# A change to a kernel

A Trainium2 kernel in Tile for eight cores. Each change is traced through the code before it is run; then its result is given, and at the end why.

## The inputs

From the reference program:

~~~python
kernel_name = 'mk_adaln_d1_jaxref_r4_572efa'
~~~

The reference program's inputs, by name, type and shape, before any split over the cores:

~~~text
L0_attn_x: bfloat16 [2, 2048, 256]
L0_attn_Wq: bfloat16 [256, 256]
L0_attn_bq: bfloat16 [256]
L0_attn_Wk: bfloat16 [256, 256]
L0_attn_bk: bfloat16 [256]
L0_attn_Wv: bfloat16 [256, 256]
L0_attn_bv: bfloat16 [256]
L0_attn_Wo: bfloat16 [256, 256]
L0_attn_bo: bfloat16 [256]
L0_ffn_w1: bfloat16 [8, 256, 128]
L0_ffn_b1: bfloat16 [8, 128]
L0_ffn_w2: bfloat16 [8, 128, 256]
L0_ffn_b2: bfloat16 [8, 256]
L0_ffn_centroids: bfloat16 [8, 256]
L0_ffn_w_route: bfloat16 [8, 256]
L0_c: bfloat16 [2, 256]
L0_wmod: bfloat16 [256, 1536]
~~~

## The kernel

This version passes the check below.

~~~python
from concourse import mybir, bass
from concourse.mybir import AxisListType, EngineType
from concourse.replica_groups import get_cc_xor_peer_info
F32 = mybir.dt.float32
BF = mybir.dt.bfloat16
A = mybir.AluOpType
ACT = mybir.ActivationFunctionType
def input_shard_spec():
    return {
        "L0_attn_x": ("core_a", ("core_b", "hbm"), None),
        "L0_c": ("core_a", None),
    }
def kernel(tc, ins, outs):
    nc = tc.nc
    V, S, P, T, SP = nc.vector, nc.scalar, nc.gpsimd, nc.tensor, nc.sync
    out = outs[0]
    groups = [list(range(8))]
    pid = nc.vector.partition_id()
    r0 = nc.vector.snap((pid // 4) * 4)
    order = tc.manual_schedule(engines={EngineType.PE, EngineType.DVE, EngineType.Activation, EngineType.SP})
    with (
        tc.sbuf_pool(name="k", bufs=1) as k,
        tc.sbuf_pool(name="w", bufs=2) as w,
        tc.psum_pool(name="ps", bufs=1) as ps,
    ):
        y = k.tile([128, 4, 256], BF, name="y")
        every = [k.tile([128, 8, 256], BF, name=f"every{t}") for t in range(4)]
        with order:
            x = k.tile([128, 4, 256], BF, name="x")
            xv = ins["L0_attn_x"][0, :, :].rearrange("(p t) e -> p t e", t=4)
            rowc = k.tile([2, 128], BF, name="rowc")
            rows = k.tile([12, 128], BF, name="rows")
            wm = k.tile([128, 2, 1536], BF, name="wm")
            wmv = ins["L0_wmod"][:, :].rearrange("(k p) n -> p k n", p=128)
            wk = k.tile([128, 2, 256], BF, name="wk")
            wv = k.tile([128, 2, 256], BF, name="wv")
            wq = k.tile([128, 2, 256], BF, name="wq")
            wo = k.tile([128, 2, 256], BF, name="wo")
            brow = k.tile([128, 512], BF, name="brow")
            w1 = k.tile([128, 8, 2, 128], BF, name="w1")
            w2 = k.tile([128, 8, 256], BF, name="w2")
            b2 = k.tile([128, 256], BF, name="b2")
            cen = k.tile([8, 256], BF, name="cen")
            wr = k.tile([8, 256], BF, name="wr")
            def wnat(n):
                return ins[n][:, :].rearrange("(c p) i -> p c i", p=128)
            def halves(n):
                return ins[n][:].rearrange("(k p) -> k p", p=128)
            dma = SP.dma_start
            dma(out=x[:, 0:2, :], in_=xv[:, 0:2, :])
            dma(out=x[:, 2:4, :], in_=xv[:, 2:4, :])
            dma(out=rowc[:], in_=ins["L0_c"][:, :].rearrange("b (k p) -> (b k) p", p=128))
            dma(out=wk[:], in_=wnat("L0_attn_Wk"))
            dma(out=wv[:], in_=wnat("L0_attn_Wv"))
            dma(out=wm[:, :, 0:512], in_=wmv[:, :, 0:512])
            P.memset(brow[:], 0.0)
            dma(out=brow[0:1, 0:256], in_=ins["L0_attn_bk"][:].unsqueeze(0))
            dma(out=brow[0:1, 256:512], in_=ins["L0_attn_bv"][:].unsqueeze(0))
            dma(out=wq[:], in_=wnat("L0_attn_Wq"))
            dma(out=rows[0:2, :], in_=halves("L0_attn_bq"))
            dma(out=rows[2:4, :], in_=halves("L0_attn_bo"))
            dma(out=rows[4:12, :], in_=ins["L0_ffn_b1"][:, :])
            dma(out=wm[:, :, 512:1536], in_=wmv[:, :, 512:1536])
            dma(out=wo[:], in_=wnat("L0_attn_Wo"))
            dma(out=cen[:], in_=ins["L0_ffn_centroids"][:, :])
            dma(out=wr[:], in_=ins["L0_ffn_w_route"][:, :])
            P.memset(b2[:], 0.0)
            dma(out=w2[:], in_=ins["L0_ffn_w2"][:, :, :].rearrange("e h d -> h e d"))
            dma(out=b2[0:8, :], in_=ins["L0_ffn_b2"][:, :])
            dma(out=w1[:], in_=ins["L0_ffn_w1"][:, :, :].rearrange("e (p k) h -> p e k h", k=2))
            dum = k.tile([128, 512], BF, name="dum")
            V.memset(dum[:], 0.0)
            ones = k.tile([128, 128], BF, name="ones")
            V.memset(ones[:], 1.0)
            warm = k.tile([128, 1], F32, name="warm")
            S.activation(warm[:], ones[:, 0:1], ACT.Exp)
            ident = k.tile([128, 128], BF, name="ident")
            P.memset(ident[:], 0.0)
            P.affine_select(out=ident[:], in_=ident[:], compare_op=A.not_equal, fill=1.0, base=0,
                            pattern=[[-1, 128]], channel_multiplier=1)
            mhalf = k.tile([128, 4], F32, name="mhalf")
            P.memset(mhalf[:], -0.5)
            mask = k.tile([128, 8, 16], F32, name="mask")
            P.memset(mask[:], 1.0)
            P.affine_select(out=mask[:], in_=mask[:], compare_op=A.is_ge, fill=0.0, base=0,
                            pattern=[[-16, 8], [0, 16]], channel_multiplier=1)
            P.affine_select(out=mask[:], in_=mask[:], compare_op=A.is_ge, fill=0.0, base=15,
                            pattern=[[16, 8], [0, 16]], channel_multiplier=-1)
            gpad = k.tile([128, 4, 128], BF, name="gpad")
            P.memset(gpad[:], 0.0)
            def dummies(n):
                d = ps.tile([128, 512], F32, tag="m", bufs=2, name="d")
                for _ in range(n):
                    T.matmul(d[:], dum[:, 0:128], dum[:], start=True, stop=True)
            dummies(9)
            def ln_stats(src, nt, nm):
                st = w.tile([128, nt, 6], F32, name="st" + nm)
                mv = w.tile([128, nt, 2], F32, name="mv" + nm)
                for i in range(nt):
                    V.bn_stats(st[:, i, :], src[:, i, :])
                for i in range(nt):
                    V.bn_aggr(mv[:, i, :], st[:, i, :])
                ve = w.tile([128, nt], F32, name="ve" + nm)
                V.tensor_scalar(ve[:], mv[:, :, 1], 1e-5, None, op0=A.add)
                rs = w.tile([128, nt], F32, name="rs" + nm)
                P.tensor_tensor(rs[:], ve[:], mhalf[:, 0:nt], op=A.pow)
                return mv, rs
            def norm(dst, src, mv, rs, i):
                V.tensor_scalar(dst[:, i, :], src[:, i, :], mv[:, i, 0:1], rs[:, i:i + 1], op0=A.subtract, op1=A.mult)
            ln = [ln_stats(x[:, 0:2, :], 2, "a")]
            cTp = ps.tile([128, 2], BF, tag="m", bufs=2, name="cTp")
            T.transpose(cTp[:], rowc[:], ident[0:2, 0:2])
            cT = k.tile([128, 2], F32, name="cT")
            V.tensor_copy(cT[:], cTp[:])
            th = k.tile([128, 2], F32, name="th")
            S.activation(th[:], cT[:], ACT.Tanh, scale=0.5)
            ln.append(ln_stats(x[:, 2:4, :], 2, "a"))
            s2 = k.tile([128, 2], F32, name="s2")
            V.scalar_tensor_tensor(s2[:], th[:], 1.0, cT[:], op0=A.add, op1=A.mult)
            shl = k.tile([128, 2, 2], BF, name="shl")
            V.tensor_copy(shl[:, :, 0], s2[:])
            V.tensor_tensor(shl[:, :, 1], s2[:], shl[:, :, 0], op=A.subtract)
            wkvT = k.tile([128, 2, 512], BF, name="wkvT")
            tp = ps.tile([128, 2, 512], BF, tag="acc", bufs=2, name="tpkv")
            for i, wt in enumerate((wk, wv)):
                for c in range(2):
                    for kk in range(2):
                        T.transpose(tp[:, kk, i * 256 + c * 128:i * 256 + c * 128 + 128], wt[:, c, kk * 128:kk * 128 + 128], ident[:])
                dummies(2)
            S.copy(wkvT[:, 1], tp[:, 1])
            S.copy(wkvT[:, 0], tp[:, 0])
            def mod_cols(chunks, nm, step=1):
                n = len(chunks) * 2
                mp = ps.tile([128, n, 2], F32, tag="m", bufs=2, name="mp" + nm)
                for j in range(n):
                    base = chunks[j // 2] * 256
                    cols = slice(base + (j % 2) * 128, base + (j % 2) * 128 + 128) if step == 1 else slice(base + j % 2, base + 256, 2)
                    for kk in range(2):
                        T.matmul(mp[:, j, :], wm[:, kk, cols], shl[:, kk, :], start=(kk == 0), stop=(kk == 1))
                mt = k.tile([128, n], F32, name="mt" + nm)
                V.tensor_reduce(mt[:], mp[:], axis=AxisListType.X, op=A.add)
                return mt
            hT = k.tile([128, 2, 512], BF, name="hT")
            xps = []
            aff1 = k.tile([128, 4], F32, name="aff1")
            for h in range(2):
                mv, rs = ln[h]
                xn = w.tile([128, 2, 256], BF, name="xn")
                for i in range(2):
                    norm(xn, x[:, 2 * h:2 * h + 2, :], mv, rs, i)
                if h == 0:
                    m_a = mod_cols((0, 1), "a")
                    V.tensor_scalar(aff1[:, 0:2], m_a[:, 0:2], 0.5, None, op0=A.mult)
                    V.tensor_scalar(aff1[:, 2:4], m_a[:, 2:4], 0.5, 1.0, op0=A.mult, op1=A.add)
                xp = ps.tile([128, 2, 256], BF, tag="tp", bufs=2, name="xp")
                for kk in range(2):
                    for i in range(2):
                        T.transpose(xp[:, kk, i * 128:i * 128 + 128], xn[:, i, kk * 128:kk * 128 + 128], ident[:])
                if h == 0:
                    dummies(2)
                sl = slice(h * 256, h * 256 + 256)
                S.activation(hT[:, 1, sl], xp[:, 1], ACT.Identity, bias=aff1[:, 1:2], scale=aff1[:, 3:4])
                V.tensor_scalar(hT[:, 0, sl], xp[:, 0], aff1[:, 2:3], aff1[:, 0:1], op0=A.mult, op1=A.add)
            sel = k.tile([128, 128], BF, name="sel")
            P.memset(sel[:], 0.0)
            P.memset(sel[0:1, :], 1.0)
            kvp = ps.tile([128, 258], F32, tag="m", bufs=2, name="kvp")
            Vt = k.tile([128, 4, 256], BF, name="Vt")
            Rt = k.tile([128, 4, 256], BF, name="Rt")
            Et = k.tile([128, 4, 256], BF, name="Et")
            def state(t):
                for src in (Rt, Et):
                    for g in range(2):
                        gs = slice(g * 128, g * 128 + 128)
                        T.matmul(kvp[:, gs], Vt[:, t, gs], src[:, t, gs], start=(t == 0 and g == 0 and src is Rt), stop=False, skip_group_check=True)
                    for g in range(2):
                        gs = slice(g * 128, g * 128 + 128)
                        T.matmul(kvp[:, 256 + g:257 + g], src[:, t, gs], ones[:, 0:1], start=False, stop=(t == 3 and src is Et), skip_group_check=True)
            for t in range(4):
                kv = ps.tile([128, 512], F32, tag="big", bufs=2, name="kv")
                T.matmul(kv[:], sel[:], brow[:], start=True, stop=False)
                for kk in range(2):
                    T.matmul(kv[:], hT[:, kk, t * 128:t * 128 + 128], wkvT[:, kk, :], start=False, stop=(kk == 1))
                if t > 0:
                    state(t - 1)
                em = w.tile([128, 256], BF, name="em")
                V.tensor_scalar(em[:], kv[:, 0:256], 0.0, None, op0=A.min)
                S.activation(Rt[:, t, :], kv[:, 0:256], ACT.Relu)
                S.activation(Et[:, t, :], em[:], ACT.Exp)
                V.tensor_copy(Vt[:, t, :], kv[:, 256:512])
            state(3)
            st = k.tile([128, 66], BF, name="kvst")
            for q in range(4):
                qs = slice(q * 32, q * 32 + 32)
                o = st[qs, 0:64].rearrange("p (g d) -> p g d", g=2)
                i_ = kvp[qs, 0:256].rearrange("p (g d) -> p g d", g=2)[:, :, q * 32:q * 32 + 32]
                if q == 3:
                    S.copy(o, i_)
                else:
                    V.tensor_copy(o, i_)
            S.copy(st[:, 64:66], kvp[:, 256:258])
            allst = k.tile([128, 8, 66], BF, name="allst")
        with tc.collective(replica_groups=groups, shared_outs=[allst[:]], sems=1) as cc:
            (recv,) = cc.sems
            inc = cc.remote_dma_broadcast_einops(allst[:], st[:], remote_sem=recv, repeat="R p f -> S p R f")
            cc.wait_inc(recv, inc, acquire=[allst[:]])
        with tc.manual_schedule(engines={EngineType.PE, EngineType.DVE, EngineType.Activation}):
            rowT = ps.tile([128, 12], BF, tag="m", bufs=2, name="rowT")
            T.transpose(rowT[:], rows[:], ident[0:12, 0:12])
            rcol = k.tile([128, 12], F32, name="rcol")
            V.tensor_copy(rcol[:], rowT[:])
            nbq = k.tile([128, 2], F32, name="nbq")
            V.tensor_scalar(nbq[:], rcol[:, 0:2], -1.0, None, op0=A.mult)
            bq1 = k.tile([128, 2], F32, name="bq1")
            V.tensor_scalar(bq1[:], rcol[:, 0:2], 1.0, None, op0=A.add)
            wqT = k.tile([128, 2, 256], BF, name="wqT")
            tpq = ps.tile([128, 2, 256], BF, tag="tp", bufs=2, name="tpq")
            for c in range(2):
                for kk in range(2):
                    T.transpose(tpq[:, kk, c * 128:c * 128 + 128], wq[:, c, kk * 128:kk * 128 + 128], ident[:])
            V.tensor_copy(wqT[:], tpq[:])
            QT = k.tile([128, 2, 512], BF, name="QT")
            for c in range(2):
                qp = ps.tile([128, 512], F32, tag="acc", bufs=2, name="qp")
                for kk in range(2):
                    T.matmul(qp[:], wqT[:, kk, c * 128:c * 128 + 128], hT[:, kk, :], start=(kk == 0), stop=(kk == 1))
                e = w.tile([128, 512], BF, name="eq")
                S.activation(e[:], qp[:], ACT.Relu, scale=-1.0, bias=nbq[:, c:c + 1])
                S.activation(e[:], e[:], ACT.Exp, scale=-1.0)
                V.scalar_tensor_tensor(QT[:, c, :], qp[:], bq1[:, c:c + 1], e[:], op0=A.add, op1=A.max)
            m_g = mod_cols((2,), "g")
            sgc = k.tile([128, 2], F32, name="sgc")
            gac = k.tile([128, 2], F32, name="gac")
            V.tensor_scalar(sgc[:], m_g[:], 0.0, 0.5, op0=A.is_ge, op1=A.subtract)
            V.scalar_tensor_tensor(gac[:], sgc[:], 2.0, m_g[:], op0=A.mult, op1=A.mult)
            V.scalar_tensor_tensor(gac[:], gac[:], 0.5, sgc[:], op0=A.max, op1=A.mult)
            wos = k.tile([128, 2, 256], BF, name="wos")
            for c in range(2):
                V.tensor_scalar(wos[:, c, :], wo[:, c, :], gac[:, c:c + 1], None, op0=A.mult)
            gboc = k.tile([128, 2], F32, name="gboc")
            V.tensor_tensor(gboc[:], rcol[:, 2:4], gac[:], op=A.mult)
            dbo = k.tile([128, 2, 128], BF, name="dbo")
            for c in range(2):
                V.tensor_scalar(dbo[:, c, :], ident[:], gboc[:, c:c + 1], None, op0=A.mult)
            woT = k.tile([128, 2, 256], BF, name="woT")
            tpo = ps.tile([128, 2, 256], BF, tag="tp", bufs=2, name="tpo")
            for c in range(2):
                for kk in range(2):
                    T.transpose(tpo[:, kk, c * 128:c * 128 + 128], wos[:, c, kk * 128:kk * 128 + 128], ident[:])
            S.copy(woT[:], tpo[:])
            acc = []
            for h in range(2):
                ac = ps.tile([128, 2, 256], F32, tag="acc", bufs=2, name=f"acc{h}")
                acc.append(ac)
                for i in range(2):
                    T.matmul(ac[:, i, :], ident[:], x[:, 2 * h + i, :], start=(i == 0), stop=False, skip_group_check=True)
                    for c in range(2):
                        T.matmul(ac[:, i, c * 128:c * 128 + 128], ones[:], dbo[:, c, :], start=False, stop=False, skip_group_check=True)
            ksb = k.tile([128, 2, 8], BF, name="ksb")
            kss = k.tile([128, 2], F32, name="kss")
            V.tensor_reduce(kss[:], allst[:, bass.ds(r0, 4), 64:66].rearrange("p r f -> p f r"), axis=AxisListType.X, op=A.add)
            V.tensor_tensor(ksb[:], kss[:].unsqueeze(2).to_broadcast([128, 2, 8]),
                            mask[:, :, 0].unsqueeze(1).to_broadcast([128, 2, 8]), op=A.mult)
            dps = []
            for h in range(2):
                dp = ps.tile([128, 2, 16], F32, tag="m", bufs=2, name="dp")
                dps.append(dp)
                for i in range(2):
                    t = 2 * h + i
                    for g in range(2):
                        T.matmul(dp[:, i, g * 8:g * 8 + 8], QT[:, g, t * 128:t * 128 + 128], ksb[:, g, :], start=True, stop=True)
            kvs = k.tile([128, 2, 32], F32, name="kvs")
            V.tensor_reduce(kvs[:].rearrange("p g d -> p (g d)"), allst[:, bass.ds(r0, 4), 0:64].rearrange("p r f -> p f r"), axis=AxisListType.X, op=A.add)
            kvb = k.tile([128, 2, 4, 32], BF, name="kvb")
            m32 = mask[:].rearrange("p (q a) d -> p q (a d)", a=2)
            for g in range(2):
                V.tensor_tensor(kvb[:, g], kvs[:, g].unsqueeze(1).to_broadcast([128, 4, 32]), m32, op=A.mult)
            mp = ps.tile([128, 2, 256], F32, tag="big", bufs=2, name="mprod")
            for g in range(2):
                T.matmul(mp[:, g, :], kvb[:, g].rearrange("p q d -> p (q d)"), woT[:, g, :], start=True, stop=True)
            M = k.tile([128, 2, 256], BF, name="M")
            S.copy(M[:], mp[:])
            zps = []
            for h in range(2):
                de = w.tile([128, 2, 16], F32, name="de")
                V.tensor_scalar(de[:], dps[h][:], 1e-6, None, op0=A.add)
                dr = w.tile([128, 2, 16], F32, name="dr")
                V.reciprocal(dr[:], de[:])
                Z = w.tile([128, 2, 16, 16], BF, name="Z")
                V.tensor_copy(Z[:, 0], dr[:, 0].unsqueeze(2).to_broadcast([128, 16, 16]))
                S.copy(Z[:, 1], dr[:, 1].unsqueeze(2).to_broadcast([128, 16, 16]))
                zp = ps.tile([128, 2, 256], F32, tag="big", bufs=2, name="zp")
                zps.append(zp)
                for i in range(2):
                    for g in range(2):
                        T.matmul(zp[:, g, i * 128:i * 128 + 128], Z[:, i, g * 8:g * 8 + 8].rearrange("p h d -> p (h d)"), ident[:], start=True, stop=True)
            S.activation(warm[:], QT[:, 1, 0:1], ACT.Gelu)
            for h in range(2):
                qz = w.tile([128, 2, 256], BF, name="qz")
                V.tensor_tensor(qz[:], zps[h][:], QT[:, :, h * 256:h * 256 + 256], op=A.mult)
                for i in range(2):
                    for g in range(2):
                        T.matmul(acc[h][:, i, :], qz[:, g, i * 128:i * 128 + 128], M[:, g, :], start=False, stop=False, skip_group_check=True)
            m_b = mod_cols((3, 4), "b", step=2)
            aff2 = k.tile([128, 4], F32, name="aff2")
            V.tensor_scalar(aff2[:, 0:2], m_b[:, 0:2], 0.5, None, op0=A.mult)
            V.tensor_scalar(aff2[:, 2:4], m_b[:, 2:4], 0.5, 1.0, op0=A.mult, op1=A.add)
            gbp = ps.tile([128, 256], F32, tag="m", bufs=2, name="gbp")
            n = 0
            for kk in range(2):
                for hl in range(2):
                    T.matmul(gbp[:], shl[:, kk, hl:hl + 1].to_broadcast([128, 128]), wm[:, kk, 1280:1536], start=(n == 0), stop=(n == 3))
                    n += 1
            sg = k.tile([128, 256], F32, name="sg")
            gb = k.tile([128, 256], F32, name="gb")
            V.tensor_scalar(sg[:], gbp[:], 0.0, 0.5, op0=A.is_ge, op1=A.subtract)
            V.scalar_tensor_tensor(gb[:], sg[:], 2.0, gbp[:], op0=A.mult, op1=A.mult)
            V.scalar_tensor_tensor(gb[:], gb[:], 0.5, sg[:], op0=A.max, op1=A.mult)
            w2g = k.tile([128, 8, 256], BF, name="w2g")
            for e in range(8):
                P.tensor_tensor(w2g[:, e, :], w2[:, e, :], gb[:], op=A.mult)
            b2g = k.tile([128, 256], BF, name="b2g")
            P.tensor_tensor(b2g[:], b2[:], gb[:], op=A.mult)
            csq = k.tile([8, 256], F32, name="csq")
            css = k.tile([8, 1], F32, name="css")
            S.activation(csq[:], cen[:], ACT.Square, accum_out=css[:])
            V.tensor_scalar(css[:], css[:], 1e-24, None, op0=A.max)
            crn = k.tile([8, 1], F32, name="crn")
            P.tensor_tensor(crn[:], css[:], mhalf[0:8, 0:1], op=A.pow)
            cn = k.tile([8, 256], BF, name="cn")
            h2T = k.tile([128, 2, 512], BF, name="h2T")
            rT = k.tile([128, 2, 16], BF, name="rT")
            tpr = ps.tile([128, 2, 16], BF, tag="m", bufs=2, name="tpr")
            def ln2(h):
                mv, rs = ln_stats(acc[h], 2, "b")
                return mv, rs
            def ln2b(h, mv, rs):
                nmr = w.tile([128, 1], F32, name="nmr")
                V.scalar_tensor_tensor(nmr[:], mv[:, 1, 0:1], -1.0, rs[:, 1:2], op0=A.mult, op1=A.mult)
                xn = w.tile([128, 2, 256], BF, name="xn2")
                norm(xn, acc[h], mv, rs, 0)
                S.activation(xn[:, 1, :], acc[h][:, 1, :], ACT.Identity, bias=nmr[:], scale=rs[:, 1:2])
                xp = ps.tile([128, 2, 256], BF, tag="tp", bufs=2, name="xp2")
                for kk in range(2):
                    for i in range(2):
                        T.transpose(xp[:, kk, i * 128:i * 128 + 128], xn[:, i, kk:256:2], ident[:])
                sl = slice(h * 256, h * 256 + 256)
                S.activation(h2T[:, 1, sl], xp[:, 1], ACT.Identity, bias=aff2[:, 1:2], scale=aff2[:, 3:4])
                V.tensor_scalar(h2T[:, 0, sl], xp[:, 0], aff2[:, 2:3], aff2[:, 0:1], op0=A.mult, op1=A.add)
            def up(h, e, ges):
                sl = slice(h * 256, h * 256 + 256)
                hp = ps.tile([128, 256], F32, tag="tp", bufs=2, name="hp")
                for kk in range(2):
                    T.matmul(hp[:], w1[:, e, kk, :], h2T[:, kk, sl], start=(kk == 0), stop=(kk == 1))
                ge = w.tile([128, 256], BF, name="ge", bufs=16)
                S.activation(ge[:], hp[:], ACT.Gelu, bias=rcol[:, 4 + e:5 + e])
                ges.append(ge)
            def route1(h):
                sl = slice(h * 256, h * 256 + 256)
                sq = w.tile([128, 2, 256], BF, name="sq")
                V.tensor_tensor(sq[:], h2T[:, :, sl], h2T[:, :, sl], op=A.mult)
                lp = ps.tile([128, 2, 17], F32, tag="m", bufs=2, name="lp")
                for i in range(2):
                    t = 2 * h + i
                    for kk in range(2):
                        T.matmul(lp[:, i, 0:16], h2T[:, kk, t * 128:t * 128 + 128], rT[:, kk, :], start=(kk == 0), stop=(kk == 1))
                    for kk in range(2):
                        T.matmul(lp[:, i, 16:17], sq[:, kk, i * 128:i * 128 + 128], ones[:, 0:1], start=(kk == 0), stop=(kk == 1))
                ss = w.tile([128, 2], F32, name="ss")
                V.tensor_scalar(ss[:], lp[:, :, 16], 1e-24, None, op0=A.max)
                rn = w.tile([128, 2], F32, name="rn")
                P.tensor_tensor(rn[:], ss[:], mhalf[:, 0:2], op=A.pow)
                return lp, rn
            def route2(h, lp, rn):
                L = w.tile([128, 2, 8], F32, name="L")
                V.tensor_tensor(L[:], lp[:, :, 8:16], rn[:].unsqueeze(2).to_broadcast([128, 2, 8]), op=A.mult)
                V.tensor_tensor(L[:], lp[:, :, 0:8], L[:], op=A.add)
                m8 = w.tile([128, 2, 8], F32, name="m8")
                for i in range(2):
                    V.max(m8[:, i, :], L[:, i, :])
                mid = w.tile([128, 2], F32, name="mid")
                V.tensor_tensor(mid[:], m8[:, :, 0], m8[:, :, 1], op=A.add)
                mk = w.tile([128, 2, 8], F32, name="mk")
                V.tensor_tensor(mk[:], L[:], m8[:, :, 1:2].to_broadcast([128, 2, 8]), op=A.is_ge)
                dd = w.tile([128, 2, 8], F32, name="dd")
                V.scalar_tensor_tensor(dd[:], mid[:].unsqueeze(2).to_broadcast([128, 2, 8]), -0.5, L[:], op0=A.mult, op1=A.add)
                gt = w.tile([128, 2, 8], F32, name="gt")
                S.activation(gt[:], dd[:], ACT.Tanh)
                return gt, mk
            def route3(h, gt, mk):
                gu = w.tile([128, 2, 8], F32, name="gu")
                V.scalar_tensor_tensor(gu[:], gt[:], 1.0, mk[:], op0=A.add, op1=A.mult)
                gs_ = w.tile([128, 2], F32, name="gsum")
                V.tensor_reduce(gs_[:], gu[:], axis=AxisListType.X, op=A.add)
                gr = w.tile([128, 2], F32, name="gr")
                V.reciprocal(gr[:], gs_[:])
                V.tensor_tensor(gpad[:, 2 * h:2 * h + 2, 0:8], gu[:], gr[:].unsqueeze(2).to_broadcast([128, 2, 8]), op=A.mult)
            def gbias(h):
                gTp = ps.tile([128, 2, 128], BF, tag="m", bufs=2, name="gTp")
                for i in range(2):
                    T.transpose(gTp[:, i, :], gpad[:, 2 * h + i, :], ident[:])
                gT = w.tile([128, 2, 128], BF, name="gT")
                V.tensor_copy(gT[:], gTp[:])
                return gT
            def gate(h, e, ges):
                gp = ps.tile([128, 256], F32, tag="big", bufs=2, name="gp")
                for i in range(2):
                    T.matmul(gp[:, i * 128:i * 128 + 128], gpad[:, 2 * h + i, e:e + 1].to_broadcast([128, 128]), ident[:], start=True, stop=True)
                hg = w.tile([128, 256], BF, name="hg", bufs=4)
                V.tensor_tensor(hg[:], gp[:], ges[e][:], op=A.mult)
                return hg
            def down(h, e, hg):
                for i in range(2):
                    T.matmul(acc[h][:, i, :], hg[:, i * 128:i * 128 + 128], w2g[:, e, :], start=False, stop=False, skip_group_check=True)
            def downb(h, gT):
                for i in range(2):
                    T.matmul(acc[h][:, i, :], gT[:, i, :], b2g[:], start=False, stop=(i == 1), skip_group_check=True)
            a0 = ln2(0)
            a1 = ln2(1)
            ln2b(0, *a0)
            V.tensor_scalar(cn[:], cen[:], crn[:], None, op0=A.mult)
            for kk in range(2):
                T.transpose(tpr[:, kk, 0:8], wr[:, kk:256:2], ident[0:8, 0:8])
                T.transpose(tpr[:, kk, 8:16], cn[:, kk:256:2], ident[0:8, 0:8])
            V.tensor_copy(rT[:], tpr[:])
            ge0, ge1 = [], []
            up(0, 0, ge0)
            r_0 = route1(0)
            up(0, 1, ge0)
            ln2b(1, *a1)
            up(0, 2, ge0)
            g_0 = route2(0, *r_0)
            up(0, 3, ge0)
            r_1 = route1(1)
            route3(0, *g_0)
            up(0, 4, ge0)
            gT0 = gbias(0)
            g_1 = route2(1, *r_1)
            route3(1, *g_1)
            up(0, 5, ge0)
            hg = [gate(0, 0, ge0), gate(0, 1, ge0)]
            up(0, 6, ge0)
            up(0, 7, ge0)
            for e in range(8):
                down(0, e, hg[e])
                if e < 6:
                    hg.append(gate(0, e + 2, ge0))
                if e < 6:
                    up(1, e, ge1)
            downb(0, gT0)
            gT1 = gbias(1)
            for i in range(2):
                (V.tensor_copy if i == 0 else S.copy)(y[:, i, :], acc[0][:, i, :])
            hg = [gate(1, 0, ge1), gate(1, 1, ge1)]
            up(1, 6, ge1)
            up(1, 7, ge1)
            for e in range(8):
                down(1, e, hg[e])
                if e < 6:
                    hg.append(gate(1, e + 2, ge1))
            downb(1, gT1)
            for i in range(2):
                (V.tensor_copy if i == 0 else S.copy)(y[:, 2 + i, :], acc[1][:, i, :])
        ov = out[:, :, :].rearrange("b (q p t) e -> p (b q) t e", q=4, p=128)
        with tc.collective(replica_groups=groups, shared_outs=[e[:] for e in every], sems=4) as cc:
            for arm in tc.SwitchCoreId([EngineType.Pool, EngineType.SP], n=128):
                me = arm.logical % 8
                if me == 0:
                    cc.wait_entry_barrier(synchronizes=[e[:] for e in every])
                    tot = sum(bin(get_cc_xor_peer_info(arm.logical, r).peer_dma_mask).count("1") for r in range(1, 8))
                    for t in range(4):
                        SP.dma_start(out=ov[:, 0, t, :], in_=y[:, t, :])
                        cc.wait_inc(cc.sems[t], tot, acquire=[every[t][:]])
                        SP.dma_start(out=ov[:, 1:8, t, :], in_=every[t][:, 1:8, :])
                else:
                    peer = get_cc_xor_peer_info(arm.logical, me)
                    for t in range(4):
                        cc.remote_dma(every[t][:, me, :], y[:, t, :], remote_sem=cc.sems[t], pid=peer.peer_pid,
                                      routing_id=peer.peer_routing_id, dma_engine_mask=peer.peer_dma_mask)
~~~

## The check

Each version is built for the chip and then run in the instruction-level simulator with its race detector on. The run must end, and the outputs must be finite and agree with the reference within bounds. A version can fail by a data race, a semaphore race, a deadlock, NaN or inf, wrong values, a read of memory that it has not written, or a refusal by the build. The simulator fills memory that was never written with NaN and refuses most reads of bytes that still belong to an earlier tile. Tile gives a tile its slot at its first write; tiles of one tag take their slots in the order in which the code first writes them, while other ready work may be reordered; a deadlock over slots is found when the kernel is built.

## Change 1, to the kernel above

~~~diff
--- before.py
+++ after.py
@@ -15,9 +15,9 @@
     V, S, P, T, SP = nc.vector, nc.scalar, nc.gpsimd, nc.tensor, nc.sync
     out = outs[0]
     groups = [list(range(8))]
-    pid = nc.vector.partition_id()
-    r0 = nc.vector.snap((pid // 4) * 4)
-    order = tc.manual_schedule(engines={EngineType.PE, EngineType.DVE, EngineType.Activation, EngineType.SP})
+    order = {EngineType.PE, EngineType.DVE, EngineType.Activation, EngineType.SP, EngineType.Pool}
+    def readers(later, earlier):
+        tc.declare_no_dep(later.ins, earlier.ins, reason="both only read the tile")
     with (
         tc.sbuf_pool(name="k", bufs=1) as k,
         tc.sbuf_pool(name="w", bufs=2) as w,
@@ -25,7 +25,9 @@
     ):
         y = k.tile([128, 4, 256], BF, name="y")
         every = [k.tile([128, 8, 256], BF, name=f"every{t}") for t in range(4)]
-        with order:
+        with tc.manual_schedule(engines=order):
+            pid = nc.vector.partition_id()
+            r0 = nc.vector.snap((pid // 4) * 4)
             x = k.tile([128, 4, 256], BF, name="x")
             xv = ins["L0_attn_x"][0, :, :].rearrange("(p t) e -> p t e", t=4)
             rowc = k.tile([2, 128], BF, name="rowc")
@@ -47,13 +49,23 @@
             def halves(n):
                 return ins[n][:].rearrange("(k p) -> k p", p=128)
             dma = SP.dma_start
+            dum = k.tile([128, 512], BF, name="dum")
+            V.memset(dum[:], 0.0)
+            ones = k.tile([128, 128], BF, name="ones")
+            V.memset(ones[:], 1.0)
+            V.memset(brow[:], 0.0)
+            V.memset(b2[:], 0.0)
+            gpad = k.tile([128, 4, 128], BF, name="gpad")
+            V.memset(gpad[:], 0.0)
+            sel = k.tile([128, 128], BF, name="sel")
+            V.memset(sel[:], 0.0)
+            V.memset(sel[0:1, :], 1.0)
             dma(out=x[:, 0:2, :], in_=xv[:, 0:2, :])
-            dma(out=x[:, 2:4, :], in_=xv[:, 2:4, :])
             dma(out=rowc[:], in_=ins["L0_c"][:, :].rearrange("b (k p) -> (b k) p", p=128))
             dma(out=wk[:], in_=wnat("L0_attn_Wk"))
             dma(out=wv[:], in_=wnat("L0_attn_Wv"))
             dma(out=wm[:, :, 0:512], in_=wmv[:, :, 0:512])
-            P.memset(brow[:], 0.0)
+            dma(out=x[:, 2:4, :], in_=xv[:, 2:4, :])
             dma(out=brow[0:1, 0:256], in_=ins["L0_attn_bk"][:].unsqueeze(0))
             dma(out=brow[0:1, 256:512], in_=ins["L0_attn_bv"][:].unsqueeze(0))
             dma(out=wq[:], in_=wnat("L0_attn_Wq"))
@@ -64,14 +76,9 @@
             dma(out=wo[:], in_=wnat("L0_attn_Wo"))
             dma(out=cen[:], in_=ins["L0_ffn_centroids"][:, :])
             dma(out=wr[:], in_=ins["L0_ffn_w_route"][:, :])
-            P.memset(b2[:], 0.0)
             dma(out=w2[:], in_=ins["L0_ffn_w2"][:, :, :].rearrange("e h d -> h e d"))
             dma(out=b2[0:8, :], in_=ins["L0_ffn_b2"][:, :])
             dma(out=w1[:], in_=ins["L0_ffn_w1"][:, :, :].rearrange("e (p k) h -> p e k h", k=2))
-            dum = k.tile([128, 512], BF, name="dum")
-            V.memset(dum[:], 0.0)
-            ones = k.tile([128, 128], BF, name="ones")
-            V.memset(ones[:], 1.0)
             warm = k.tile([128, 1], F32, name="warm")
             S.activation(warm[:], ones[:, 0:1], ACT.Exp)
             ident = k.tile([128, 128], BF, name="ident")
@@ -86,13 +93,11 @@
                             pattern=[[-16, 8], [0, 16]], channel_multiplier=1)
             P.affine_select(out=mask[:], in_=mask[:], compare_op=A.is_ge, fill=0.0, base=15,
                             pattern=[[16, 8], [0, 16]], channel_multiplier=-1)
-            gpad = k.tile([128, 4, 128], BF, name="gpad")
-            P.memset(gpad[:], 0.0)
             def dummies(n):
                 d = ps.tile([128, 512], F32, tag="m", bufs=2, name="d")
                 for _ in range(n):
                     T.matmul(d[:], dum[:, 0:128], dum[:], start=True, stop=True)
-            dummies(9)
+            dummies(5)
             def ln_stats(src, nt, nm):
                 st = w.tile([128, nt, 6], F32, name="st" + nm)
                 mv = w.tile([128, nt, 2], F32, name="mv" + nm)
@@ -107,28 +112,46 @@
                 return mv, rs
             def norm(dst, src, mv, rs, i):
                 V.tensor_scalar(dst[:, i, :], src[:, i, :], mv[:, i, 0:1], rs[:, i:i + 1], op0=A.subtract, op1=A.mult)
-            ln = [ln_stats(x[:, 0:2, :], 2, "a")]
+            hT = k.tile([128, 2, 512], BF, name="hT")
+            aff1 = k.tile([128, 4], F32, name="aff1")
+            ln, xns, kvs_, ems = {}, {}, {}, {}
+            def stats(t):
+                ln[t] = ln_stats(x[:, t:t + 1, :], 1, f"a{t}")
+            def norm1(t):
+                xns[t] = k.tile([128, 1, 256], BF, name=f"xn{t}")
+                norm(xns[t], x[:, t:t + 1, :], *ln[t], 0)
+            def flip(t):
+                xp = ps.tile([128, 2, 128], BF, tag="tp", bufs=2, name="xp")
+                for kk in range(2):
+                    T.transpose(xp[:, kk], xns[t][:, 0, kk * 128:kk * 128 + 128], ident[:])
+                sl = slice(t * 128, t * 128 + 128)
+                a = V.tensor_scalar(hT[:, 0, sl], xp[:, 0], aff1[:, 2:3], aff1[:, 0:1], op0=A.mult, op1=A.add)
+                b = S.activation(hT[:, 1, sl], xp[:, 1], ACT.Identity, bias=aff1[:, 1:2], scale=aff1[:, 3:4])
+                readers(b, a)
+            stats(0)
+            stats(1)
             cTp = ps.tile([128, 2], BF, tag="m", bufs=2, name="cTp")
             T.transpose(cTp[:], rowc[:], ident[0:2, 0:2])
             cT = k.tile([128, 2], F32, name="cT")
             V.tensor_copy(cT[:], cTp[:])
             th = k.tile([128, 2], F32, name="th")
             S.activation(th[:], cT[:], ACT.Tanh, scale=0.5)
-            ln.append(ln_stats(x[:, 2:4, :], 2, "a"))
+            norm1(0)
             s2 = k.tile([128, 2], F32, name="s2")
             V.scalar_tensor_tensor(s2[:], th[:], 1.0, cT[:], op0=A.add, op1=A.mult)
             shl = k.tile([128, 2, 2], BF, name="shl")
             V.tensor_copy(shl[:, :, 0], s2[:])
             V.tensor_tensor(shl[:, :, 1], s2[:], shl[:, :, 0], op=A.subtract)
+            norm1(1)
             wkvT = k.tile([128, 2, 512], BF, name="wkvT")
-            tp = ps.tile([128, 2, 512], BF, tag="acc", bufs=2, name="tpkv")
             for i, wt in enumerate((wk, wv)):
+                dummies(2)
+                tp = ps.tile([128, 2, 256], BF, tag="acc", bufs=2, name="tpkv")
                 for c in range(2):
                     for kk in range(2):
-                        T.transpose(tp[:, kk, i * 256 + c * 128:i * 256 + c * 128 + 128], wt[:, c, kk * 128:kk * 128 + 128], ident[:])
-                dummies(2)
-            S.copy(wkvT[:, 1], tp[:, 1])
-            S.copy(wkvT[:, 0], tp[:, 0])
+                        T.transpose(tp[:, kk, c * 128:c * 128 + 128], wt[:, c, kk * 128:kk * 128 + 128], ident[:])
+                S.copy(wkvT[:, :, i * 256:i * 256 + 256], tp[:])
+            dummies(2)
             def mod_cols(chunks, nm, step=1):
                 n = len(chunks) * 2
                 mp = ps.tile([128, n, 2], F32, tag="m", bufs=2, name="mp" + nm)
@@ -140,30 +163,13 @@
                 mt = k.tile([128, n], F32, name="mt" + nm)
                 V.tensor_reduce(mt[:], mp[:], axis=AxisListType.X, op=A.add)
                 return mt
-            hT = k.tile([128, 2, 512], BF, name="hT")
-            xps = []
-            aff1 = k.tile([128, 4], F32, name="aff1")
-            for h in range(2):
-                mv, rs = ln[h]
-                xn = w.tile([128, 2, 256], BF, name="xn")
-                for i in range(2):
-                    norm(xn, x[:, 2 * h:2 * h + 2, :], mv, rs, i)
-                if h == 0:
-                    m_a = mod_cols((0, 1), "a")
-                    V.tensor_scalar(aff1[:, 0:2], m_a[:, 0:2], 0.5, None, op0=A.mult)
-                    V.tensor_scalar(aff1[:, 2:4], m_a[:, 2:4], 0.5, 1.0, op0=A.mult, op1=A.add)
-                xp = ps.tile([128, 2, 256], BF, tag="tp", bufs=2, name="xp")
-                for kk in range(2):
-                    for i in range(2):
-                        T.transpose(xp[:, kk, i * 128:i * 128 + 128], xn[:, i, kk * 128:kk * 128 + 128], ident[:])
-                if h == 0:
-                    dummies(2)
-                sl = slice(h * 256, h * 256 + 256)
-                S.activation(hT[:, 1, sl], xp[:, 1], ACT.Identity, bias=aff1[:, 1:2], scale=aff1[:, 3:4])
-                V.tensor_scalar(hT[:, 0, sl], xp[:, 0], aff1[:, 2:3], aff1[:, 0:1], op0=A.mult, op1=A.add)
-            sel = k.tile([128, 128], BF, name="sel")
-            P.memset(sel[:], 0.0)
-            P.memset(sel[0:1, :], 1.0)
+            m_a = mod_cols((0, 1), "a")
+            V.tensor_scalar(aff1[:, 2:4], m_a[:, 2:4], 0.5, 1.0, op0=A.mult, op1=A.add)
+            V.tensor_scalar(aff1[:, 0:2], m_a[:, 0:2], 0.5, None, op0=A.mult)
+            stats(2)
+            flip(0)
+            flip(1)
+            stats(3)
             kvp = ps.tile([128, 258], F32, tag="m", bufs=2, name="kvp")
             Vt = k.tile([128, 4, 256], BF, name="Vt")
             Rt = k.tile([128, 4, 256], BF, name="Rt")
@@ -176,18 +182,55 @@
                     for g in range(2):
                         gs = slice(g * 128, g * 128 + 128)
                         T.matmul(kvp[:, 256 + g:257 + g], src[:, t, gs], ones[:, 0:1], start=False, stop=(t == 3 and src is Et), skip_group_check=True)
-            for t in range(4):
-                kv = ps.tile([128, 512], F32, tag="big", bufs=2, name="kv")
+            def project(t):
+                kv = kvs_[t] = ps.tile([128, 512], F32, tag="big", bufs=2, name="kv")
                 T.matmul(kv[:], sel[:], brow[:], start=True, stop=False)
                 for kk in range(2):
                     T.matmul(kv[:], hT[:, kk, t * 128:t * 128 + 128], wkvT[:, kk, :], start=False, stop=(kk == 1))
-                if t > 0:
-                    state(t - 1)
+            def feature(t):
                 em = w.tile([128, 256], BF, name="em")
-                V.tensor_scalar(em[:], kv[:, 0:256], 0.0, None, op0=A.min)
-                S.activation(Rt[:, t, :], kv[:, 0:256], ACT.Relu)
+                kv = kvs_[t]
+                a = V.tensor_scalar(em[:], kv[:, 0:256], 0.0, None, op0=A.min)
+                b = V.tensor_scalar(Rt[:, t, :], kv[:, 0:256], 0.0, None, op0=A.max)
+                c = S.copy(Vt[:, t, :], kv[:, 256:512])
                 S.activation(Et[:, t, :], em[:], ACT.Exp)
-                V.tensor_copy(Vt[:, t, :], kv[:, 256:512])
+                readers(c, a)
+                readers(c, b)
+            project(0)
+            feature(0)
+            norm1(2)
+            project(1)
+            flip(2)
+            norm1(3)
+            feature(1)
+            project(2)
+            flip(3)
+            feature(2)
+            state(0)
+            project(3)
+            feature(3)
+            state(1)
+            rowT = ps.tile([128, 12], BF, tag="m", bufs=2, name="rowT")
+            T.transpose(rowT[:], rows[:], ident[0:12, 0:12])
+            rcol = k.tile([128, 12], F32, name="rcol")
+            V.tensor_copy(rcol[:], rowT[:])
+            nbq = k.tile([128, 2], F32, name="nbq")
+            V.tensor_scalar(nbq[:], rcol[:, 0:2], -1.0, None, op0=A.mult)
+            bq1 = k.tile([128, 2], F32, name="bq1")
+            V.tensor_scalar(bq1[:], rcol[:, 0:2], 1.0, None, op0=A.add)
+            wqT = k.tile([128, 2, 256], BF, name="wqT")
+            tpq = ps.tile([128, 2, 256], BF, tag="tp", bufs=2, name="tpq")
+            for c in range(2):
+                for kk in range(2):
+                    T.transpose(tpq[:, kk, c * 128:c * 128 + 128], wq[:, c, kk * 128:kk * 128 + 128], ident[:])
+            S.copy(wqT[:], tpq[:])
+            state(2)
+            qps = []
+            for c in range(2):
+                qp = ps.tile([128, 512], F32, tag="acc", bufs=2, name="qp")
+                qps.append(qp)
+                for kk in range(2):
+                    T.matmul(qp[:], wqT[:, kk, c * 128:c * 128 + 128], hT[:, kk, :], start=(kk == 0), stop=(kk == 1))
             state(3)
             st = k.tile([128, 66], BF, name="kvst")
             for q in range(4):
@@ -204,30 +247,20 @@
             (recv,) = cc.sems
             inc = cc.remote_dma_broadcast_einops(allst[:], st[:], remote_sem=recv, repeat="R p f -> S p R f")
             cc.wait_inc(recv, inc, acquire=[allst[:]])
-        with tc.manual_schedule(engines={EngineType.PE, EngineType.DVE, EngineType.Activation}):
-            rowT = ps.tile([128, 12], BF, tag="m", bufs=2, name="rowT")
-            T.transpose(rowT[:], rows[:], ident[0:12, 0:12])
-            rcol = k.tile([128, 12], F32, name="rcol")
-            V.tensor_copy(rcol[:], rowT[:])
-            nbq = k.tile([128, 2], F32, name="nbq")
-            V.tensor_scalar(nbq[:], rcol[:, 0:2], -1.0, None, op0=A.mult)
-            bq1 = k.tile([128, 2], F32, name="bq1")
-            V.tensor_scalar(bq1[:], rcol[:, 0:2], 1.0, None, op0=A.add)
-            wqT = k.tile([128, 2, 256], BF, name="wqT")
-            tpq = ps.tile([128, 2, 256], BF, tag="tp", bufs=2, name="tpq")
-            for c in range(2):
-                for kk in range(2):
-                    T.transpose(tpq[:, kk, c * 128:c * 128 + 128], wq[:, c, kk * 128:kk * 128 + 128], ident[:])
-            V.tensor_copy(wqT[:], tpq[:])
+        with tc.manual_schedule(engines=order - {EngineType.SP}):
             QT = k.tile([128, 2, 512], BF, name="QT")
-            for c in range(2):
-                qp = ps.tile([128, 512], F32, tag="acc", bufs=2, name="qp")
-                for kk in range(2):
-                    T.matmul(qp[:], wqT[:, kk, c * 128:c * 128 + 128], hT[:, kk, :], start=(kk == 0), stop=(kk == 1))
+            es = []
+            for c in range(2):
                 e = w.tile([128, 512], BF, name="eq")
-                S.activation(e[:], qp[:], ACT.Relu, scale=-1.0, bias=nbq[:, c:c + 1])
-                S.activation(e[:], e[:], ACT.Exp, scale=-1.0)
-                V.scalar_tensor_tensor(QT[:, c, :], qp[:], bq1[:, c:c + 1], e[:], op0=A.add, op1=A.max)
+                es.append(e)
+                if c == 0:
+                    S.activation(e[:], qps[c][:], ACT.Relu, scale=-1.0, bias=nbq[:, c:c + 1])
+                    S.activation(e[:], e[:], ACT.Exp, scale=-1.0)
+                else:
+                    V.tensor_scalar(e[:], qps[c][:], rcol[:, c:c + 1], 0.0, op0=A.add, op1=A.min)
+                    S.activation(e[:], e[:], ACT.Exp)
+            for c in range(2):
+                V.scalar_tensor_tensor(QT[:, c, :], qps[c][:], bq1[:, c:c + 1], es[c][:], op0=A.add, op1=A.max)
             m_g = mod_cols((2,), "g")
             sgc = k.tile([128, 2], F32, name="sgc")
             gac = k.tile([128, 2], F32, name="gac")
~~~

### Trace

1. The diff, hunk by hunk.
- `order` becomes a plain set that gains Pool. `readers(later, earlier)` wraps `tc.declare_no_dep`.
- `pid` and `r0` move inside the first `manual_schedule` block.
- `dum`, `ones`, `brow`, `b2`, `gpad` and `sel` are now filled by VectorE ahead of the loads. The load of `x[:, 2:4, :]` moves after `wm[:, :, 0:512]`. `dummies(9)` becomes `dummies(5)`.
- LayerNorm 1 goes per tile: `stats(t)`, `norm1(t)`, `flip(t)`. It touches w tiles `…a{t}`, k tiles `xn{t}`, and PSUM tag `tp` with `xp` [128,2,128] bf16.
- `tpkv` becomes two [128,2,256] tiles of tag `acc`, each evacuated by one `S.copy`.
- The k/v loop becomes `project`, `feature` and `state` (tags `big`, `m`). `Rt` moves to VectorE and `Vt` to ScalarE.
- `rowT`, `tpq` and the `qp` matmuls move before the collective (tags `m`, `tp`, `acc`).
- The second block's schedule gains Pool, and the second `e` takes another formula.

2. Early fills. `V.memset(brow[:], 0.0)` precedes `dma(out=brow[0:1, 0:256], ...)`, and `V.memset(b2[:], 0.0)` precedes `dma(out=b2[0:8, :], ...)`. Both loads overlap the fill in the same tile, so Tile orders them. `sel` gets zeros and then row 0 gets ones before `project(0)` reads it. `gpad` is zeroed before `gbias` reads all 128 columns. No byte is read unwritten.

3. Load order. `stats(0)` and `stats(1)` read t=0 and t=1 from the first load. `stats(2)` and `stats(3)` read the second load, which is still written earlier in the program. The load of `wq` precedes the moved `tpq` transposes, and `rows` is loaded before `rowT`.

4. Do four statistics overflow w's two slots? The VectorE order is `stats(0)`, `stats(1)`, `norm1(0)`, `norm1(1)`, `stats(2)`, `stats(3)`, `norm1(2)`, `norm1(3)`. With separate names, each has its own tag. With one shared tag, `stats(2)` takes the slot that `norm1(0)` has already finished with. Neither reading closes a cycle. `xn0` to `xn3` are separate names in the one-slot pool, as `every0` to `every3` are.

5. Tag `m`, two slots, in order of first write: d(5) in slot 0, `cTp` in 1, d in 0, d in 1, d in 0, `mpa` in 1, `kvp` in 0, `rowT` in 1, `mpg` in 1. The second d needs `V.tensor_copy(cT[:], cTp[:])`, which is earlier in the program. `kvp` stays live from `state(0)` to the `st` copies, and only `rowT` is first written in that span. `mpg` comes after those copies. No cycle.

6. Tag `big`: kv0 and kv1 fill both slots. `project(2)` needs kv0 released by `feature(0)`, and `project(3)` needs kv1 released by `feature(1)`. Both are earlier. Tag `tp`: `flip(2)` needs the xp of `flip(0)`, then `flip(3)` that of `flip(1)`, then `tpq` that of `flip(2)`. Tag `acc`: tpkv, tpkv, qp0, qp1, acc0, acc1. The two `qp` follow the wkvT copies, and `acc0` follows the QT operations. Four tags with two banks each still make eight banks.

7. Does Pool in program order deadlock? Its sequence is ident, mhalf, mask, the four `rs` powers, then after the collective `w2g`, `b2g`, `crn`, and the later `rs` and `rn`. Every operand comes from an earlier program line, for example `ss` before `rn`. No Pool operand lies in PSUM, since `gb` was written to SBUF. This closes.

8. Values. `wkvT[:, :, i * 256:i * 256 + 256]` receives the same blocks as before: i=0 holds Wk, i=1 holds Wv. `Rt = max(kv, 0)` equals Relu. For c=1, `e = exp(min(q + b, 0))`, and for c=0, `exp(-relu(-q - b))`: the same function. `rcol[:, 1:2]` is the second half of bq, copied before use. `hT` columns t*128 are written by `flip(t)` before `project(t)`: on PE the order is project(1), flip(2), project(2), flip(3), project(3). The `qp` matmuls come after all four flips.

9. The `kvp` accumulation. Only the first matmul of `state(0)` has start set. The Trainium skill's PSUM page says that clears the bits of the whole bank on the written quadrants, so the other columns overwrite once and then add. The intervening `rowT`, `tpq` and `qp` matmuls write other tiles in other banks. The sum is intact.

10. `readers` in `flip`. The lines are `a = V.tensor_scalar(hT[:, 0, sl], xp[:, 0], ...)`, `b = S.activation(hT[:, 1, sl], xp[:, 1], ...)` and `readers(b, a)`. Do the writes overlap? `hT[:, 0, sl]` and `hT[:, 1, sl]` are disjoint in SBUF, so no bytes are written twice. The reads: `xp` is 2*128*2 = 512 bytes per partition, all in one 2 KiB bank and on all four quadrants. `xp[:, 0]` is bytes 0 to 255 and `xp[:, 1]` bytes 256 to 511 of that bank.

11. What orders `a` and `b`? Both wait for the same transposes, and for `aff1`, which was written earlier on VectorE. With no edge between them, the two engines may start once those are done. Tile's same-bank serialization of two engines was the guard, and `declare_no_dep` takes it away for this pair. The Trainium skill's page "PSUM — Partial Sum Buffer" says that a VectorE read and a ScalarE read of one bank and quadrant at once collide, disjoint columns included, and that colliding readers get wrong data. The stated reason, that both only read the tile, does not satisfy that rule.

12. The same in `feature`. `a` and the Rt write `b` read `kv[:, 0:256]` on VectorE, while `c = S.copy(Vt[:, t, :], kv[:, 256:512])` reads the other half of the same 2048-byte bank. `readers(c, a)` and `readers(c, b)` free `c` of both. At t=0 all three wait on the last matmul of `project(0)`; `c` can run beside `a`. The middle trip t=2 and the last t=3 repeat it. `S.activation(Et..., em)` still waits for `a`, but it comes after `c` on ScalarE and so orders nothing for `c`.

13. Could something incidental order them? In `flip(0)`, ScalarE's earlier work is the wkvT copies, and VectorE's is `stats(2)`. Neither waits on the other's `xp` read. In `feature(0)` nothing on ScalarE before `c` depends on `a`. Slot reuse stays safe, because a release depends on all accessors; that protects later writers and does not separate the two readers.

14. The rest. `pid` and `r0` are still produced before the `bass.ds(r0, 4)` reads. `order - {EngineType.SP}` is a valid set expression. The final collective is unchanged.

15. Weighing. Slots, values, first writes and Pool order all close. What stays open is the pair of unordered VectorE and ScalarE reads of one PSUM bank, first met in `flip(0)` and repeated in every `flip` and `feature`. Overlap is likely, since both readers become ready on the same transposes or matmuls. How the checker treats two reads of one bank is not in the printed lines; if it counts only pairs with a write, nothing else found would stop the version. The forecast is a PSUM bank conflict, with a real chance of passing.

Verdict before the run: it fails with a data race (chance of passing: 46 in 100).

### Result

The version failed with a data race.

~~~text
concourse.bass_interp.WorkerRaceCondition: Worker process crashed during simulation: 1 (exit code 1), 2 (exit code 1), 3 (exit code 1), 4 (exit code 1), 5 (exit code 1), 6 (exit code 1), 7 (exit code 1), 8 (exit code 1)
Worker 1 raised bass_rust.PsumBankConflict: PSUM bank conflict (core 0): DVE READ(xp_251) and the earlier Activation READ(xp_251) both use PSUM bank 4, partitions 0-31, and nothing orders them: the earlier instruction is Activation instruction #5 and engine DVE is only synchronized with Activation instructions through #2. Two engines may not access one 2048-byte PSUM bank within the same 32-partition quadrant at the same time, reads included and whether or not their bytes overlap (here partitions 0-127 on Activation and 0-127 on DVE): the bank is one single-ported RAM per partition and the har [cut]
Prior Instruction I-255 : ACT Activation wait:S[PE_88]>=30 out=[dt.bfloat16@hT_175_set+512:[[1024, 128], [1, 128]]] in=[dt.bfloat16@xp_251_set+128:[[256, 128], [1, 128]], dt.float32@aff1_176_set+1:[[4, 128], [1, 1]], dt.float32@aff1_176_set+3:[[4, 128], [1, 1]], 0] func=ActivationFunctionType.Identity  update:S[Activation_88]++1 layer=timed_kernel
Current Instruction I-254 : DVE TensorScalarPtr wait:S[PE_88]>=30 out=[dt.bfloat16@hT_175_set:[[1024, 128], [1, 128]]] in=[dt.bfloat16@xp_251_set:[[256, 128], [1, 128]], dt.float32@aff1_176_set+2:[[4, 128], [1, 1]], dt.float32@aff1_176_set:[[4, 128], [1, 1]]] op0=AluOpType.mult reverse0=False op1=AluOpType.add reverse1=False apply_transpose=False is_tensor_scalar_addr=False is_scalar_tensor_tensor=False is_tensor_tensor_scan=False negate_second_output=False  update:S[DVE_88]++1 layer=timed_kernel
~~~

## Trying a fix

Steps 10 and 11 name this fault: in `flip(0)`, DVE I-254 and Activation I-255 read `xp_251` in bank 4, both waiting only for PE_88 >= 30. Step 12 finds the twin in `feature`. A repair must restore the dropped edges, so every `readers` call goes.

~~~diff
--- before.py
+++ after.py
@@ -17,6 +17,4 @@
     groups = [list(range(8))]
     order = {EngineType.PE, EngineType.DVE, EngineType.Activation, EngineType.SP, EngineType.Pool}
-    def readers(later, earlier):
-        tc.declare_no_dep(later.ins, earlier.ins, reason="both only read the tile")
     with (
         tc.sbuf_pool(name="k", bufs=1) as k,
@@ -126,7 +124,6 @@
                     T.transpose(xp[:, kk], xns[t][:, 0, kk * 128:kk * 128 + 128], ident[:])
                 sl = slice(t * 128, t * 128 + 128)
-                a = V.tensor_scalar(hT[:, 0, sl], xp[:, 0], aff1[:, 2:3], aff1[:, 0:1], op0=A.mult, op1=A.add)
-                b = S.activation(hT[:, 1, sl], xp[:, 1], ACT.Identity, bias=aff1[:, 1:2], scale=aff1[:, 3:4])
-                readers(b, a)
+                V.tensor_scalar(hT[:, 0, sl], xp[:, 0], aff1[:, 2:3], aff1[:, 0:1], op0=A.mult, op1=A.add)
+                S.activation(hT[:, 1, sl], xp[:, 1], ACT.Identity, bias=aff1[:, 1:2], scale=aff1[:, 3:4])
             stats(0)
             stats(1)
@@ -191,10 +188,8 @@
                 em = w.tile([128, 256], BF, name="em")
                 kv = kvs_[t]
-                a = V.tensor_scalar(em[:], kv[:, 0:256], 0.0, None, op0=A.min)
-                b = V.tensor_scalar(Rt[:, t, :], kv[:, 0:256], 0.0, None, op0=A.max)
-                c = S.copy(Vt[:, t, :], kv[:, 256:512])
+                V.tensor_scalar(em[:], kv[:, 0:256], 0.0, None, op0=A.min)
+                V.tensor_scalar(Rt[:, t, :], kv[:, 0:256], 0.0, None, op0=A.max)
+                S.copy(Vt[:, t, :], kv[:, 256:512])
                 S.activation(Et[:, t, :], em[:], ACT.Exp)
-                readers(c, a)
-                readers(c, b)
             project(0)
             feature(0)
~~~

Without the declarations, Tile again serializes the two engines on one PSUM bank: ScalarE follows VectorE in each `flip` and `feature`. These edges point forward in program order, so they close no cycle, and no tile, slot or byte count changes. The remaining risk is a second fault in the moved blocks or in Pool's fixed order, which the early stop at `flip(0)` would have hidden; the trace found none, so passing is likely. Chance of passing: 90 in 100.

The patched version passed the check.

The run confirms that the deletions pass and that no other fault that the check finds remains in the patched version; nothing was run on a chip. The patch cures the fault: Tile orders both pairs again. It gives up the overlap of the paired VectorE and ScalarE reads in `flip` and `feature`. "A repair must restore the dropped edges" is too strong: separate PSUM tiles for the halves would also keep the two engines in different banks, though the four tags already take all eight banks and would have to make room. The `feature` edits had no run of their own.

## Why change 1 failed

The deciding rule stands in the message and in the Trainium skill's PSUM page: two engines may not access one bank within one quadrant at once, reads included, disjoint bytes included. Before the change, Tile's same-bank serialization protected these reads.

A chip would go wrong where the reads overlap: the page measures ScalarE-read with VectorE-read raising `PSUM_COLLISION`, with wrong data for colliding readers.

The trace in hindsight. The forecast was right. Steps 10 and 11 decided it. Step 12's pair in `feature` was not reached by the failing run; it follows from the same rule. Step 5 has a slip: by its own list the second `d` takes the slot of the first, and it is the third `d` that takes the slot of `cTp` and needs the copy to `cT`. That copy is earlier in the program all the same, so its conclusion holds. Step 15 left open how the checker treats "two reads of one bank"; the message settles that with "reads included".

To carry over. Where a change removes the dependency between accesses of two different engines to one PSUM tile, check whether both land in one bank and quadrant: neither being reads nor touching disjoint bytes makes them safe, while a kept dependency or separate PSUM tiles do.
